# A change to a kernel

A Trainium2 kernel in raw Bass. Each change is traced through the code before it is run; then its result is given, and at the end why.

## The inputs

The reference program's inputs, by name, type and shape:

~~~text
x: float32 [8, 100, 256]
ctx_512: float32 [8, 1444, 64]
L0_xattn_Wq: float32 [256, 256]
L0_xattn_Wkv_expand: float32 [512, 64]
L0_xattn_Wout: float32 [256, 256]
L0_ffn_router_w: float32 [8, 256]
L0_ffn_gate_up_proj: float32 [8, 256, 1024]
L0_ffn_down_proj: float32 [8, 512, 256]
L0_ffn_shared_gate_w: float32 [256, 512]
L0_ffn_shared_up_w: float32 [256, 512]
L0_ffn_shared_down_w: float32 [512, 256]
L1_xattn_Wq: float32 [2048, 256]
L1_xattn_w_kc_q: float32 [16, 128, 192]
L1_xattn_w_kc_kv: float32 [16, 128, 64]
L1_xattn_W_qr: float32 [16, 192, 64]
L1_xattn_W_kr: float32 [16, 64, 64]
L1_xattn_Wo: float32 [256, 2048]
L1_ffn_w_gate: float32 [1024, 256]
L1_ffn_w_up: float32 [1024, 256]
L1_ffn_w_down: float32 [256, 1024]
L1_ffn_ln_weight: float32 [1024]
~~~

## The kernel

This version passes the check below. Parts that the changes do not touch are left out, as marked.

~~~python
from contextlib import ExitStack
import concourse.bass as bass
from concourse import mybir
F32 = mybir.dt.float32
F32R = mybir.dt.float32r
BF16 = mybir.dt.bfloat16
I32 = mybir.dt.int32
ALU = mybir.AluOpType
ACT = mybir.ActivationFunctionType
AX = mybir.AxisListType
B, S, D = 8, 100, 256
T = B * S
HT = T // 2
DC = D // 128
LC, CD = 1444, 64
# ... lines 16 to 19 left out
NE, FI = 8, 512
FM = FI // 128
QK, QB, RD = 128, 192, 64
KT = 12
KP = -(-LC // KT)
KL = LC - (KP - 1) * KT
# ... lines 26 to 30 left out
F1 = 1024
FC = F1 // 128
SLOTS = NG * KT
# ... lines 34 to 46 left out
ROTATE_SLOT = (4, 5, 7, 8, 10, 11)
LN_EPS, RMS_EPS, Q_EPS, Q_MAX = 1e-5, 1e-6, 1e-5, 127.0
ROUND = 12582912.0
MASKED = -1e30
# ... lines 51 to 58 stand in the diff
def key_start(t):
    return t * KP if t <= KL else KL * KP + (t - KL) * (KP - 1)
def m_rows(i):
# ... lines 62 to 67 left out
def build(nc, x, ctx_in, wq0, wkv0, wout0, router, gate_up, down, sh_gate, sh_up, sh_down,
          wq1, kcq, kckv, wqr, wkr, wo1, fg, fu, fd, lnw, rope_q, rope_kc, rope_ks, out):
    with ExitStack() as ctx:
        def sem(name):
            return ctx.enter_context(nc.semaphore(name))
# ... lines 73 to 75 left out
        cursor = [0]
        def size_of(shape, dt):
            n = 2 if dt == BF16 else 4
            for d in shape[1:]:
                n *= d
            return -(-n // 32) * 32
        def place(name, shape, dt=F32):
            at = cursor[0]
            cursor[0] += size_of(shape, dt)
            assert cursor[0] <= total, (name, cursor[0])
            return nc.alloc_sbuf_tensor_at(name, shape, dt, offset=slab_at + at)
        x_sb = place("x_sb", [S, B, D])
# ... lines 88 to 95 left out
        wgT = place("wgT", [128, DC, F1], BF16)
        wuT = place("wuT", [128, DC, F1], BF16)
        wdT = place("wdT", [128, FC, D], BF16)
        wmean = place("wmean", [128, 3])
        wcol = place("wcol", [128, 3])
        wsum = place("wsum", [128, 3])
        winv = place("winv", [128, 3])
        stats = place("stats", [S, B, 6])
        mv = place("mv", [S, B, 2])
        veps = place("veps", [S, B])
        rstd = place("rstd", [S, B])
# ... lines 107 to 109 left out
        slot = place("slot", [S, B], I32)
        owner = place("owner", [S, NT], I32)
        mx0 = [place(f"mx0_{i}", [S, NH]) for i in range(2)]
        rec0 = place("rec0", [S, NH])
        ones = place("ones", [128, CD])
# ... lines 115 to 131 left out
        cursor[0] = after_fixed
# ... lines 133 to 135 left out
        fw = place("fw", [128, 2 * F1])
        after_fw = cursor[0]
        fq = [place(f"fq{i}", [128, 2 * F1], BF16) for i in range(3)]
        end_2 = cursor[0]
        cursor[0] = after_fixed
        kv = [place(f"kv{i}", [KP, KT, 2 * CD + 1], F32R) for i in range(2)]
# ... lines 142 to 148 left out
        assert cursor[0] <= after_qb
        cursor[0] -= 2 * size_of([S, D], F32)
# ... lines 151 to 158 left out
        before_t = place("before_t", [S, NT, NE])
        owner_f = place("owner_f", [S, NT])
        slot_f = place("slot_f", [S, B])
        assert cursor[0] <= after_qb
        cursor[0] = after_qb
        kv += [place(f"kv{i}", [KP, KT, 2 * CD + 1], F32R) for i in range(2, KV_BUF)]
        ctu = place("ctu", [128, GQ])
        ct = place("ct", [128, GQ])
        lnw_b = place("lnw_b", [S, F1])
        sums = [place(f"sums{i}", [CD + 1, HT]) for i in range(2)]
        end_3 = cursor[0]
        after_stage = max(end_1, end_2, end_3)
        cursor[0] = after_stage
        xnT = place("xnT", [128, DC, T])
# ... lines 173 to 175 left out
        ctx0T = place("ctx0T", [CD, T])
        ctx0 = place("ctx0", [S, B, CD])
        cursor[0] = max(cursor[0], after_stage + 3 * size_of([128, DC, T], F32))
# ... lines 179 to 181 left out
        qT = place("qT", [128, NG, T])
        kT = place("kT", [128, NG, T])
        vaug = place("vaug", [S, B, NH, HS])
        sm = [place(f"sm{i}", [S, NH, S]) for i in range(2)]
        turned_once = cursor[0]
# ... lines 187 to 189 left out
        cursor[0] = turned_once
# ... lines 191 to 193 left out
        cursor[0] = after_fw
# ... lines 195 to 197 left out
        cursor[0] = after_stage + size_of([128, DC, T], F32)
        sgu = place("sgu", [128, DC, 2, FI])
        sdn = place("sdn", [128, FM, D])
# ... lines 201 to 208 stand in the diff
        xsT = [place(f"xsT{i}", [128, DC, TR]) for i in range(2)]
        xs = [place(f"xs{i}", [TR, D]) for i in range(XBUF)]
        tri = place("tri", [S, S])
# ... lines 212 to 217 stand in the diff
        ys_dram = nc.dram_tensor("ys_scratch", [NT * TR, D], F32, kind="Internal").ap()
        cursor[0] = after_stage
        khl = [place(f"khl{i}", [128, LC], F32R) for i in range(2)]
# ... lines 221 to 235 left out
        sg1 = place("sg1", [S, F1])
        h1 = place("h1", [S, F1])
        hq = place("hq", [S, F1], BF16)
        hqT = place("hqT", [128, FC, S], BF16)
        inv = [place(f"inv{i}", [S, HG]) for i in range(2)]
        ps = ctx.enter_context(nc.psum_tensor("ps", [128, 8, 512], F32))
# ... lines 242 to 244 left out
        ld_e = [sem(f"ld_e{i}") for i in range(EBUF)]
        ld_xs = [sem(f"ld_xs{i}") for i in range(XBUF)]
# ... lines 247 to 249 left out
        ld_rk, ld_lnw = sem("ld_rk"), sem("ld_lnw")
        set_up, pool_step = sem("set_up"), sem("pool_step")
        dve_step = sem("dve_step")
        var_ready, rstd_ready, xn_ready = sem("var_ready"), sem("rstd_ready"), sem("xn_ready")
        w_turned, w_kept = sem("w_turned"), sem("w_kept")
        proj_done, proj_kept_a, proj_kept_v = sem("proj_done"), sem("proj_kept_a"), sem("proj_kept_v")
        st_turned, st_kept, st_product, st_product_kept = (
            sem("st_turned"), sem("st_kept"), sem("st_product"), sem("st_product_kept"))
        qb_product, qb_kept_a, qb_kept_v = sem("qb_product"), sem("qb_kept_a"), sem("qb_kept_v")
        w_abs, w_mean, w_scaled = sem("w_abs"), sem("w_mean"), sem("w_scaled")
        fq_turned, fq_kept = sem("fq_turned"), sem("fq_kept")
        s0_done, s0_masked, s0_max, s0_shifted, s0_exp = (
            sem("s0_done"), sem("s0_masked"), sem("s0_max"), sem("s0_shifted"), sem("s0_exp"))
        vaug_set, vT_kept, v_turned = sem("vaug_set"), sem("vT_kept"), sem("v_turned")
        p0_turned, p0_kept_a, p0_kept_v = sem("p0_turned"), sem("p0_kept_a"), sem("p0_kept_v")
        pv0_done, ao_ready, o0_turned, o0_kept, out0_done, x1_ready = (
            sem("pv0_done"), sem("ao_ready"), sem("o0_turned"), sem("o0_kept"), sem("out0_done"), sem("x1_ready"))
        var2_ready, rstd2_ready, xn2_ready, xn2_turned, xn2_kept = (
            sem("var2_ready"), sem("rstd2_ready"), sem("xn2_ready"), sem("xn2_turned"), sem("xn2_kept"))
# ... lines 269 to 275 stand in the diff
            sem("xs_turned"), sem("xsT_kept"), sem("t_gate"), sem("t_up"), sem("t_silu"), sem("hT_ready"),
            sem("t_down"), sem("ys_kept"))
        ys_stored = [sem(f"ys_stored{i}") for i in range(2)]
        x2_ready = sem("x2_ready")
        var3_ready, rstd3_ready, xn3_ready, x3_turned, x3_kept = (
            sem("var3_ready"), sem("rstd3_ready"), sem("xn3_ready"), sem("x3_turned"), sem("x3_kept"))
# ... lines 282 to 304 left out
        def load_shared(sp):
            sp.dma_start(sgu[:, :, 0, :], sh_gate.rearrange("(c p) n -> p c n", p=128)).then_inc(ld_sh, 16)
            sp.dma_start(sgu[:, :, 1, :], sh_up.rearrange("(c p) n -> p c n", p=128)).then_inc(ld_sh, 16)
            sp.dma_start(sdn[:, :, :], sh_down.rearrange("(m p) n -> p m n", p=128)).then_inc(ld_sh, 16)
# ... lines 309 to 314 stand in the diff
        def load_slots(sp, t):
            if t >= XBUF:
                sp.wait_ge(xs_turned, t - XBUF + 1)
            sp.dma_start(xs[t % XBUF][:, :], xs_dram[TR * t:TR * t + TR, :]).then_inc(ld_xs[t % XBUF], 16)
# ... lines 319 to 321 left out
        def load_ternary(sp, i):
            if i:
                sp.wait_ge(w_scaled, i)
            dst = fw[:, :].rearrange("p (r n) -> p r n", r=2 if i == 2 else FC)
            sp.dma_start(dst, (fg, fu, fd)[i].rearrange("(r p) n -> p r n", p=128)).then_inc(ld_f[i], 16)
        def load_keys(sp, b):
            if b >= 2:
                sp.wait_ge(kv_ready, KT // 2 * (b - 1))
            c = craw[b % 2]
            sp.dma_start(c[0:KP - 1, :, :], ctx_in[b, 0:(KP - 1) * KT, :].rearrange("(p t) d -> p t d", t=KT)).then_inc(ld_craw[b % 2], 16)
            sp.dma_start(c[KP - 1:KP, 0:KL, :], ctx_in[b, (KP - 1) * KT:LC, :].rearrange("(p t) d -> p t d", t=KL)).then_inc(ld_craw[b % 2], 16)
# ... lines 333 to 336 left out
        def _(sp):
            sp.dma_start(x_sb[:, :, :], x.rearrange("b s d -> s b d")).then_inc(ld_x, 16)
# ... lines 339 to 349 left out
            sp.dma_start(xs_dram.rearrange("(t p) d -> p t d", p=TR),
                         zero[:, :].unsqueeze(1).to_broadcast([TR, NT, D])).then_inc(xs_cleared, 16)
# ... lines 352 to 356 left out
            load_ternary(sp, 0)
            sp.wait_ge(qb_product, NH)
            for dst, src in ((ropekc, rope_kc), (ropeks, rope_ks)):
                sp.dma_start(dst[0:KP - 1, :, :], src[0:(KP - 1) * KT, :].rearrange("(p t) d -> p t d", t=KT)).then_inc(ld_rk, 16)
                sp.dma_start(dst[KP - 1:KP, 0:KL, :], src[(KP - 1) * KT:LC, :].rearrange("(p t) d -> p t d", t=KL)).then_inc(ld_rk, 16)
# ... lines 362 to 381 stand in the diff
                sp.wait_ge(m_kept, b + 1)
                if b >= 2:
                    sp.wait_ge(s_done, SLOTS * (b - 1))
# ... lines 385 to 397 left out
        def rotate_keys(pool, step, b, j):
            c, k = craw[b % 2], kv[b % KV_BUF]
            h = CD // 2
            r, t = slice(0, key_rows(2 * j)), slice(2 * j, 2 * j + 2)
            if j == 0:
                pool.wait_ge(ld_craw[b % 2], 32 * (b // 2 + 1))
                if b >= KV_BUF:
                    pool.wait_ge(pv_done, SLOTS * (b - KV_BUF + 1))
            nc.gpsimd.tensor_tensor(kcos[r, :, :], c[r, t, :], ropekc[r, t, :], ALU.mult)
            nc.gpsimd.tensor_tensor(ksin[r, :, 0:h], c[r, t, h:CD], ropeks[r, t, 0:h], ALU.mult)
            step(nc.gpsimd.tensor_tensor(ksin[r, :, h:CD], c[r, t, 0:h], ropeks[r, t, h:CD], ALU.mult))
            step(nc.gpsimd.tensor_tensor(kraw[r, :, :], kcos[r, :, :], ksin[r, :, :], ALU.add))
            step(nc.gpsimd.tensor_copy(k[r, t, CD:2 * CD], kraw[r, :, :]))
            nc.gpsimd.tensor_tensor(k[r, t, 0:CD], kraw[r, :, :], k[r, t, CD:2 * CD].bitcast(F32), ALU.subtract)\
                .then_inc(kv_ready, 1)
            pool.wait_ge(kv_ready, KT // 2 * b + j + 1)
        def norm_x4(pool, power, b):
            pool.wait_ge(var4_ready, b + 1)
            power(rstd4[:, :], veps4[:, :], S).then_inc(rstd4_ready, 1)
        def norm_h(pool, power, b):
            pool.wait_ge(varh_ready, b + 1)
            power(rstdh[:, :], vh[:, :], S).then_inc(rstdh_ready, 1)
        @block.gpsimd
        def _(pool):
            steps = [0]
            def step(ins):
                steps[0] += 1
                ins.then_inc(pool_step, 1)
                pool.wait_ge(pool_step, steps[0])
            def power(dst, src, rows):
                return nc.gpsimd.tensor_tensor(dst, src, mhalf[0:rows, 0:src.shape[1]], ALU.pow)
# ... lines 429 to 433 left out
            nc.gpsimd.memset(ones[:, :], 1.0).then_inc(set_up, 1)
# ... lines 435 to 444 left out
            for t in range(NT):
# ... lines 446 to 455 left out
            power(rstd[:, :], veps[:, :], S).then_inc(rstd_ready, 1)
# ... lines 457 to 459 left out
            for i in range(B + 2):
                if i < B:
                    pool.wait_ge(s0_max, i + 1)
                    nc.gpsimd.tensor_tensor(sm[i % 2][:, :, :], sm[i % 2][:, :, :],
                                            mx0[i % 2][:, :].unsqueeze(2).to_broadcast([S, NH, S]),
                                            ALU.subtract).then_inc(s0_shifted, 1)
                if i >= 2:
                    b = i - 2
                    pool.wait_ge(var2_ready, b + 1)
                    power(rstd[:, b:b + 1], veps[:, b:b + 1], S).then_inc(rstd2_ready, 1)
            pool.wait_ge(xs_cleared, 16)
            pool.wait_ge(slot_ready, 1)
            for b in range(B):
                nc.gpsimd.indirect_dma_start(xs_dram, bass.IndirectOffsetOnAxis(ap=slot[:, b:b + 1], axis=0),
                                             xn[:, b, :], None).then_inc(scattered, 16)
            pool.wait_ge(qb_product, NH)
# ... lines 476 to 503 stand in the diff
                    pool.wait_ge(ph_ready, k + 1)
                    if k >= PS_BUF:
                        pool.wait_ge(pv_done, k - PS_BUF + 1)
                    r = slice(0, key_rows(k % KT))
                    nc.gpsimd.tensor_tensor(pl[k % PS_BUF][r, :], pt[k % PT_BUF][r, :], ph[k % PS_BUF][r, :].bitcast(F32),
                                            ALU.subtract).then_inc(pl_ready, 1)
                    if b and s == X4_SLOT:
                        pool.wait_ge(pl_ready, k + 1)
                        norm_x4(pool, power, b - 1)
                    if b and s == H_NORM_SLOT:
                        pool.wait_ge(pl_ready, k + 1)
                        norm_h(pool, power, b - 1)
                    if b + 2 < B and s in ROTATE_SLOT:
                        rotate_keys(pool, step, b + 2, ROTATE_SLOT.index(s))
            pool.wait_ge(pl_ready, SLOTS * B)
            norm_x4(pool, power, B - 1)
            norm_h(pool, power, B - 1)
        @block.tensor
        def _(pe):
            mm, turn = nc.tensor.matmul, nc.tensor.transpose
# ... lines 524 to 565 left out
            for n in range(2):
                pe.wait_ge(w_kept, 8 + 2 * n)
                for g in range(NG):
# ... lines 569 to 574 left out
                    mm(o[:, 0:HT], wkT[:, g, :], ctx0T[:, HT * n:HT * n + HT], start=True, stop=True).then_inc(proj_done, 1)
                    job += 1
            for b in range(B):
                o = proj_bank()
                mm(o[0:S, 0:D], ctx0T[:, S * b:S * b + S], wvT[:, :], start=True, stop=True).then_inc(proj_done, 1)
# ... lines 580 to 637 left out
            for step in range(B + 3):
# ... lines 639 to 694 left out
                if 2 <= step <= B + 1:
# ... lines 696 to 699 left out
                    for c in range(DC):
                        last = mm(ps[0:S, 7, 0:D], oT[:, c, :], woutT[:, c, :], start=c == 0, stop=c == DC - 1)
# ... lines 702 to 715 left out
            def rank_tokens():
# ... lines 717 to 719 left out
                mm(ps[0:S, 7, ROUTE_AT:ROUTE_AT + B * NE], tri[:, :], flat, start=True, stop=False)
                for d in range(1, B):
                    mm(ps[0:S, 7, ROUTE_AT + NE * d:ROUTE_AT + NE * B], ones[0:S, 0:1].to_broadcast([S, S]),
                       flat[:, 0:NE * (B - d)], start=False, stop=d == B - 1)
                for b in range(B):
                    last = mm(ps[0:S, 7, TOTAL_AT:TOTAL_AT + NE], ones[0:S, 0:1].to_broadcast([S, S]), eq[:, b, :],
# ... lines 726 to 728 left out
            for k in range(2 * FM):
                n, m = k // FM, k % FM
                if k >= 2:
                    pe.wait_ge(hs_ready, k - 1)
                for a, done in ((0, sg_done), (1, su_done)):
                    for c in range(DC):
                        last = mm(ps[:, 2 * (k % 2) + a, 0:HT], sgu[:, c, a, 128 * m:128 * m + 128],
                                  xnT[:, c, HT * n:HT * n + HT], start=c == 0, stop=c == DC - 1)
# ... lines 737 to 756 stand in the diff
            def expert_in(t, a):
                if a == 0:
                    pe.wait_ge(xsT_kept, t + 1)
                    pe.wait_ge(ld_e[t % EBUF], 32 * (t // EBUF + 1))
                    if t >= 2:
                        pe.wait_ge(hT_ready, t - 1)
                    else:
                        pe.wait_ge(hs_ready, 2 * FM)
                for m in range(FM):
                    for c in range(DC):
                        last = mm(ps[:, 2 * (t % 2) + a, TR * m:TR * m + TR],
                                  egu[t % EBUF][:, c, FI * a + 128 * m:FI * a + 128 * m + 128], xsT[t % 2][:, c, :],
                                  start=c == 0, stop=c == DC - 1)
                last.then_inc(t_up if a else t_gate, 1)
            def expert_out(t):
                pe.wait_ge(hT_ready, t + 1)
# ... lines 773 to 776 left out
                for m in range(FM):
                    last = mm(ps[:, 6 + t % 2, 0:D], hT[t % 2][:, m, :], edn[t % EBUF][:, m, :], start=m == 0, stop=m == FM - 1)
                last.then_inc(t_down, 1)
            turn_slots(0)
            for t in range(NT):
                expert_in(t, 0)
                expert_in(t, 1)
                if t + 1 < NT:
# ... lines 785 to 798 stand in the diff
                    if i < 2:
                        part = src[:, j, 128 * half:128 * half + 128]
                    else:
# ... lines 802 to 808 stand in the diff
                    last = turn(ps[:, 4, S * c:S * c + S], xn3[:, 128 * c:128 * c + 128], ident[0:S, 0:S])
                last.then_inc(x3_turned, 1)
            def q_big(b, g):
# ... lines 812 to 815 left out
                for i in range(HG):
                    h = HG * g + i
                    for c in range(DC):
                        mm(ps[:, 4, S * i:S * i + S], wqb[:, c, h, 0:128], x3T[:, c, :], start=c == 0, stop=c == DC - 1)
                for i in range(HG // 2):
                    h = HG * g + 2 * i
                    for c in range(DC):
                        last = mm(ps[:, 5, S * i:S * i + S], wqt[:, c, h:h + 2, :].rearrange("p h q -> p (h q)"),
                                  x3T[:, c, :], start=c == 0, stop=c == DC - 1)
                last.then_inc(qbig_done, 1)
            def q_latent(b, g):
# ... lines 827 to 832 left out
                for i in range(HG):
                    h = HG * g + i
                    for j in range(3):
                        last = mm(ps[0:CD, 6, S * i:S * i + S], amat[:, h, j, :],
                                  xyz[k % 2][:, j, i, :], start=j == 0, stop=j == 2)
                last.then_inc(q_done, 1)
            def turn_keys(b, j):
                pe.wait_ge(kv_ready, KT // 2 * b + 2 * j + 2)
# ... lines 841 to 844 left out
                for t in range(4 * j, 4 * j + 4):
                    at = key_start(t) - key_start(4 * j)
                    last = turn(ps[:, 7, at:at + key_rows(t)], kv[b % KV_BUF][0:key_rows(t), t, 0:2 * CD].bitcast(F32),
                                ident[0:key_rows(t), 0:key_rows(t)])
                last.then_inc(k_turned, 1)
            def max_tile(b, i):
# ... lines 851 to 857 left out
                for n in range(3):
                    if before >= 0:
                        pe.wait_ge(m_reduced, 3 * before + n + 1)
                    mm(ps[0:w, max_bank(b, i) + n, 0:MN], qh[b % 2][:, 128 * i:128 * i + w],
# ... lines 862 to 877 left out
            def values(k):
# ... lines 879 to 887 left out
                mm(bank[0:CD + 1, :], w[r, t, CD:2 * CD + 1], lo[r, :], start=False, stop=t == KT - 1).then_inc(pv_done, 1)
# ... lines 889 to 905 left out
            def attention_out(b):
# ... lines 907 to 909 left out
                for h in range(GH):
                    last = mm(ps[0:S, 6, 0:D], ct[:, S * h:S * h + S], bmat[:, h, :], start=h == 0, stop=h == GH - 1)
# ... lines 912 to 922 left out
            def gate_and_up(b, half):
# ... lines 924 to 926 left out
                else:
                    pe.wait_ge(xq_kept, b + 1)
                    pe.wait_ge(x3_ready, b + 1)
                    for n in range(2):
                        for c in range(DC):
                            last = mm(ps[0:S, 5 + n, :], xqT[:, c, :], wgT[:, c, 512 * n:512 * n + 512],
                                      start=c == 0, stop=c == DC - 1)
                    last.then_inc(g_done, 1)
                for c in range(DC):
                    last = mm(ps[0:S, 4, :], xqT[:, c, :], wuT[:, c, 512 * half:512 * half + 512],
# ... lines 937 to 945 left out
            def ffn_down(b):
                pe.wait_ge(hq_kept, b + 1)
                maxima_read(b, DOWN_SLOT)
                for f in range(FC):
                    last = mm(ps[0:S, 5, 0:D], hqT[:, f, :], wdT[:, f, :], start=f == 0, stop=f == FC - 1)
                last.then_inc(down1_done, 1)
            def feed_forward_read(b, s):
                if s > XQ_SLOT:
                    pe.wait_ge(xq_kept, b + 1)
                if s > GU_SLOT[1]:
                    pe.wait_ge(h1_part, 2 * b + 2)
                if s > HQ_SLOT:
# ... lines 958 to 972 stand in the diff
            max_tile(0, 1)
            q_big(0, 3)
            max_tile(0, 2)
# ... lines 976 to 981 left out
            for b in range(B):
# ... lines 983 to 985 left out
                for s in range(SLOTS):
# ... lines 987 to 990 left out
                    if (b or s >= KT) and s % KT == TURN_AT:
                        turn_sums(NG * b + s // KT - 1)
                    if (b or s >= KT) and s % KT == SPREAD_AT:
                        spread_sums(NG * b + s // KT - 1)
                    if b + 1 < B:
                        if s == X_SLOT:
                            turn_x3(b + 1)
                        if s in BIG_SLOT:
                            q_big(b + 1, BIG_SLOT.index(s))
                        if s in LAT_SLOT:
                            q_latent(b + 1, LAT_SLOT.index(s))
                    if b + 1 < B and s in KEY_SLOT:
                        turn_keys(b + 1, KEY_SLOT.index(s))
                    if b:
# ... lines 1005 to 1008 left out
                        if s in GU_SLOT:
                            gate_and_up(b - 1, GU_SLOT.index(s))
# ... lines 1011 to 1014 left out
                    if b + 1 < B:
                        if s in M_SLOT:
                            if b:
                                feed_forward_read(b - 1, s)
                            max_tile(b + 1, M_SLOT.index(s))
# ... lines 1020 to 1033 left out
        def _(act):
# ... lines 1035 to 1116 left out
            for k in range(2 * FM):
                act.wait_ge(sg_done, k + 1)
                if k >= 2:
                    act.wait_ge(hs_ready, k - 1)
                nc.scalar.activation(sg[k % 2][:, 0:HT], ps[:, 2 * (k % 2), 0:HT], ACT.Silu).then_inc(sh_silu, 1)
            def keep_slots(t):
# ... lines 1123 to 1125 left out
                keep(xsT[t % 2][:, :, :].rearrange("p c q -> p (c q)"), ps[:, 4 + t % 2, 0:DC * TR]).then_inc(xsT_kept, 1)
# ... lines 1127 to 1132 left out
            for t in range(NT):
                act.wait_ge(t_gate, t + 1)
                if t >= 2:
                    act.wait_ge(hT_ready, t - 1)
                else:
                    act.wait_ge(hs_ready, 2 * FM)
                nc.scalar.activation(sg[t % 2][:, :], ps[:, 2 * (t % 2), :], ACT.Silu).then_inc(t_silu, 1)
                if t + 1 < NT:
                    keep_slots(t + 1)
# ... lines 1142 to 1148 stand in the diff
                if i < 2:
                    last = keep((wgT, wuT)[i][:, half, :], o)
                else:
                    last = keep(wdT[:, 4 * half:4 * half + 4, :].rearrange("p f n -> p (f n)"), o)
                last.then_inc(fq_kept, 1)
# ... lines 1154 to 1177 left out
            def keep_context(q):
                act.wait_ge(pv_done, KT * (q + 1))
# ... lines 1180 to 1199 left out
            def turn_hq(b):
                act.wait_ge(hq_turned, b + 1)
                o = ps[:, 4, :].bitcast(BF16)
# ... lines 1203 to 1211 stand in the diff
            for b in range(B):
                for s in range(SLOTS):
                    k = SLOTS * b + s
# ... lines 1215 to 1219 left out
                    rows = key_rows(k % KT)
                    nc.scalar.activation(pt[k % PT_BUF][0:rows, :], ps[0:rows, k % 2, 0:HT], ACT.Exp)
                    nc.scalar.activation(ph[k % PS_BUF][0:rows, :], ps[0:rows, k % 2, 0:HT], ACT.Exp).then_inc(ph_ready, 1)
                    if b + 1 < B:
                        if s == X_SLOT:
                            keep_x3(b + 1)
                        if s in KEY_SLOT:
                            keep_keys(b + 1, KEY_SLOT.index(s))
                        if s in LAT_SLOT:
                            keep_q(b + 1, LAT_SLOT.index(s))
                    if (b or s >= KT) and s % KT == KEEP_AT:
                        keep_context(NG * b + s // KT - 1)
# ... lines 1232 to 1248 left out
        def _(dve):
            steps = [0]
            tt, ts, stt = nc.vector.tensor_tensor, nc.vector.tensor_scalar, nc.vector.scalar_tensor_tensor
            def step(ins):
                steps[0] += 1
                ins.then_inc(dve_step, 1)
                dve.wait_ge(dve_step, steps[0])
            dve.wait_ge(ld_x, 16)
            for b in range(B):
                last = nc.vector.bn_stats(stats[:, b, :], x_sb[:, b, :])
            step(last)
            for b in range(B):
                last = nc.vector.bn_aggr(mv[:, b, :], stats[:, b, :])
            step(last)
            dve.wait_ge(set_up, SET_UP)
            ts(veps[:, :], mv[:, :, 1], LN_EPS, None, ALU.add).then_inc(var_ready, 1)
            dve.wait_ge(rstd_ready, 1)
            for b in range(B):
                ts(xn[:, b, :], x_sb[:, b, :], mv[:, b, 0:1], rstd[:, b:b + 1], ALU.subtract, ALU.mult).then_inc(xn_ready, 1)
# ... lines 1268 to 1283 left out
            for s in range(B + 3):
                if s < B:
# ... lines 1286 to 1289 left out
                    tt(m[:, :, :].rearrange("p (i g) k -> p i g k", i=HG),
                       ps[0:S, 0:HG, 0:HT].rearrange("p i (g k) -> p i g k", g=NG),
                       mask[:, :].unsqueeze(1).unsqueeze(1).to_broadcast([S, HG, NG, S]), ALU.add).then_inc(s0_masked, 1)
# ... lines 1293 to 1306 left out
                if 2 <= s <= B + 1:
                    b = s - 2
                    dve.wait_ge(out0_done, b + 1)
                    tt(x_sb[:, b, :], x_sb[:, b, :], ps[0:S, 7, 0:D], ALU.add).then_inc(x1_ready, 1)
                    dve.wait_ge(x1_ready, b + 1)
                    step(nc.vector.bn_stats(stats[:, b, :], x_sb[:, b, :]))
                    step(nc.vector.bn_aggr(mv[:, b, :], stats[:, b, :]))
                    ts(veps[:, b:b + 1], mv[:, b, 1:2], LN_EPS, None, ALU.add).then_inc(var2_ready, 1)
                    dve.wait_ge(rstd2_ready, b + 1)
                    ts(xn[:, b, :], x_sb[:, b, :], mv[:, b, 0:1], rstd[:, b:b + 1], ALU.subtract, ALU.mult).then_inc(xn2_ready, 1)
                if 1 <= s <= B:
# ... lines 1318 to 1322 left out
                    step(nc.vector.reciprocal(rec0[:, :], o[:, :, HD]))
                    tt(ao[:, :].rearrange("p (h d) -> p h d", d=HD), o[:, :, 0:HD],
                       rec0[:, :].unsqueeze(2).to_broadcast([S, NH, HD]), ALU.mult).then_inc(ao_ready, 1)
            dve.wait_ge(logits_done, 1)
            lg = ps[0:S, 6, LG_AT:LG_AT + B * NE].rearrange("p (b e) -> p b e", e=NE)
            def over(v):
                return v.unsqueeze(2).to_broadcast([S, B, NE])
            nc.vector.tensor_reduce(top[:, :], lg, AX.X, ALU.max).then_inc(top_ready, 1)
            dve.wait_ge(top_ready, 1)
            step(tt(eq[:, :, :], lg, over(top[:, :]), ALU.is_equal))
            step(tt(cand[:, :, :], eq[:, :, :], order[:, :].unsqueeze(1).to_broadcast([S, B, NE]), ALU.mult))
            step(nc.vector.tensor_reduce(pick[:, :], cand[:, :, :], AX.X, ALU.max))
            tt(eq[:, :, :], cand[:, :, :], over(pick[:, :]), ALU.is_equal).then_inc(oh_ready, 1)
            dve.wait_ge(gate_ready, 1)
            for b in range(B):
                ts(xn[:, b, :], xn[:, b, :], gatev[:, b:b + 1], None, ALU.mult)
# ... lines 1339 to 1341 left out
            step(tt(over_n[:, :, :], total.unsqueeze(2).to_broadcast([S, NE, NTE]),
                    step_j[:, :].unsqueeze(1).to_broadcast([S, NE, NTE]), ALU.is_gt))
            step(nc.vector.tensor_reduce(need[:, :], over_n[:, :, :], AX.X, ALU.add))
            step(tt(begin_part[:, :, :], need[:, :].unsqueeze(1).to_broadcast([S, NE, NE]), ahead[:, :, :], ALU.mult))
            step(nc.vector.tensor_reduce(begin[:, :], begin_part[:, :, :], AX.X, ALU.add))
            step(tt(cand[:, :, :], rank, begin[:, :].unsqueeze(1).to_broadcast([S, B, NE]), ALU.add))
            step(tt(cand[:, :, :], cand[:, :, :], eq[:, :, :], ALU.mult))
            step(nc.vector.tensor_reduce(slot_f[:, :], cand[:, :, :], AX.X, ALU.add))
            nc.vector.tensor_copy(slot[:, :], slot_f[:, :]).then_inc(slot_ready, 1)
            step(stt(end[:, :], need[:, :], float(TR), begin[:, :], ALU.mult, ALU.add))
            step(tt(before_t[:, :, :], end[:, :].unsqueeze(1).to_broadcast([S, NT, NE]),
                    step_t[:, :].unsqueeze(2).to_broadcast([S, NT, NE]), ALU.is_le))
            step(nc.vector.tensor_reduce(owner_f[:, :], before_t[:, :, :], AX.X, ALU.add))
            ts(owner[:, :], owner_f[:, :], float(NE - 1), None, ALU.min).then_inc(owner_ready, 1)
            def weight_sum(i):
# ... lines 1357 to 1369 stand in the diff
                dve.wait_ge(su_done, k + 1)
# ... lines 1371 to 1382 stand in the diff
                if t >= 2:
# ... lines 1384 to 1406 stand in the diff
            def rope(b, g):
                k = NG * b + g
                dve.wait_ge(qbig_done, k + 1)
# ... lines 1410 to 1412 left out
                for j in range(2):
                    tt(o[:, j, :, :], ps[:, 4, 0:HT].rearrange("p (i q) -> p i q", i=HG),
                       ropeq[:, j, :].unsqueeze(1).to_broadcast([128, HG, S]), ALU.mult)
                for j in range(2):
                    for a in range(2):
                        last = tt(o[CD * j:CD * j + CD, 2, a:HG:2, :],
                                  ps[CD * a:CD * a + CD, 5, 0:HT // 2].rearrange("p (i q) -> p i q", i=HG // 2),
                                  ropeq[CD * a:CD * a + CD, 2 + j, :].unsqueeze(1).to_broadcast([CD, HG // 2, S]), ALU.mult)
                last.then_inc(rope_done, 1)
            def low_q(b, g):
# ... lines 1423 to 1425 left out
                tt(ql[b % 2][0:CD, cols], ps[0:CD, 6, 0:HT], qh[b % 2][0:CD, cols].bitcast(F32), ALU.subtract).then_inc(q_lo, 1)
# ... lines 1427 to 1439 left out
            def invert_sums(q):
# ... lines 1441 to 1443 left out
                nc.vector.reciprocal(inv[q % 2][:, :], ps[0:S, 7, 0:HG]).then_inc(sums_inverted, 1)
            def divide(q):
# ... lines 1446 to 1451 left out
                tt(ct[p, cols], ctu[p, cols], ps[p, 7, 0:HT], ALU.mult).then_inc(c_ready, 1)
            def residual(b):
                dve.wait_ge(o_done, b + 1)
                tt(x_sb[:, b, :], x_sb[:, b, :], ps[0:S, 6, 0:D], ALU.add).then_inc(x3_ready, 1)
                dve.wait_ge(x3_ready, b + 1)
                step(nc.vector.bn_stats(stats4[:, :], x_sb[:, b, :]))
                step(nc.vector.bn_aggr(mv4[:, :], stats4[:, :]))
                ts(veps4[:, :], mv4[:, 1:2], LN_EPS, None, ALU.add).then_inc(var4_ready, 1)
            def quantise_x(b):
# ... lines 1461 to 1464 left out
                step(ts(xn4[:, :], x_sb[:, b, :], mv4[:, 0:1], rstd4[:, 0:1], ALU.subtract, ALU.mult))
                step(nc.vector.tensor_reduce(qsc[:, 4:5], xn4[:, :], AX.X, ALU.max, apply_absolute_value=True))
                step(ts(qsc[:, 4:5], qsc[:, 4:5], Q_EPS, None, ALU.max))
                step(nc.vector.reciprocal(qsc[:, 5:6], qsc[:, 4:5]))
                step(ts(qsc[:, 5:6], qsc[:, 5:6], Q_MAX, None, ALU.mult))
                step(ts(xn4[:, :], xn4[:, :], qsc[:, 5:6], ROUND, ALU.mult, ALU.add))
                ts(qsc[:, 2:3], qsc[:, 4:5], 1.0 / Q_MAX, wmean[0:S, 0:1], ALU.mult, ALU.mult)
                ts(qsc[:, 3:4], qsc[:, 4:5], 1.0 / Q_MAX, wmean[0:S, 1:2], ALU.mult, ALU.mult)
                ts(xq[:, :], xn4[:, :], ROUND, Q_MAX, ALU.subtract, ALU.min).then_inc(xq_ready, 1)
            def hidden(b, half):
# ... lines 1475 to 1477 left out
                stt(h1[:, cols], ps[0:S, 4, :], qsc[:, 3:4], sg1[:, cols], ALU.mult, ALU.mult).then_inc(h1_part, 1)
            def hidden_norm(b):
                dve.wait_ge(h1_square, b + 1)
                ts(vh[:, :], ssq[:, 0:1], 1.0 / F1, RMS_EPS, ALU.mult, ALU.add).then_inc(varh_ready, 1)
# ... lines 1482 to 1487 stand in the diff
                    step(ts(qsc[:, 6:7], qsc[:, 6:7], Q_EPS, None, ALU.max))
                    step(nc.vector.reciprocal(qsc[:, 7:8], qsc[:, 6:7]))
                    step(ts(qsc[:, 7:8], qsc[:, 7:8], Q_MAX, None, ALU.mult))
                    step(ts(qsc[:, 0:1], qsc[:, 6:7], 1.0 / Q_MAX, wmean[0:S, 2:3], ALU.mult, ALU.mult))
                elif part == 2:
                    step(ts(h1[:, :], h1[:, :], qsc[:, 7:8], ROUND, ALU.mult, ALU.add))
                else:
                    if b:
                        dve.wait_ge(hq_turned, b)
                    ts(hq[:, :], h1[:, :], ROUND, Q_MAX, ALU.subtract, ALU.min).then_inc(hq_ready, 1)
            def result(b):
                dve.wait_ge(down1_done, b + 1)
# ... lines 1500 to 1508 stand in the diff
            dve.wait_ge(tails_set, 2)
            rope(0, 2)
            reduce_max(0, 0)
# ... lines 1512 to 1521 left out
            norm_x3(1)
            for b in range(B):
                for s in range(SLOTS):
                    if (b or s >= KT) and s % KT == TURN_AT:
                        invert_sums(NG * b + s // KT - 1)
                    if (b or s >= KT) and s % KT == SPREAD_AT:
                        divide(NG * b + s // KT - 1)
                    if b + 1 < B:
                        if s in BIG_SLOT:
                            rope(b + 1, BIG_SLOT.index(s))
                        if s in LAT_SLOT:
                            low_q(b + 1, LAT_SLOT.index(s))
                    if b:
# ... lines 1535 to 1538 left out
                        if s in GU_SLOT:
                            hidden(b - 1, GU_SLOT.index(s))
                        if s == SQ_SLOT:
                            hidden_norm(b - 1)
                        if s in QH_SLOT:
                            quantise_h(b - 1, QH_SLOT.index(s))
                        if s == DOWN_SLOT:
                            result(b - 1)
                    if b + 1 < B and s in M_SLOT:
                        reduce_max(b + 1, M_SLOT.index(s))
                        if s == M_SLOT[-1]:
                            join_max(b + 1)
                    if s == MX_SLOT and b + 2 < B:
                        norm_x3(b + 2)
# ... lines 1553 to 1559 left out
            for part in range(4):
                quantise_h(B - 1, part)
# ... lines 1562 to 1567 left out
        return np.repeat(np.sin(f), 2, axis=-1), np.repeat(np.cos(f), 2, axis=-1)
# ... lines 1569 to 1599 left out
~~~

## The check

Each version is built for the chip and then run in the instruction-level simulator with its race detector on. The run must end, and the outputs must be finite and agree with the reference within bounds. A version can fail by a data race, a semaphore race, a deadlock, NaN or inf, wrong values, a read of memory that it has not written, or a refusal by the build. The simulator fills memory that was never written with NaN and refuses most reads of bytes that still belong to an earlier tile.

## Change 1, to the kernel above

~~~diff
--- before.py
+++ after.py
@@ -51,8 +51,10 @@
 TR = 128
 NT = NE + (T - NE) // TR
 NTE = -(-T // TR)
-EBUF, XBUF = 3, 3
+EBUF, XBUF = 4, 3
+MEAN_AT = (0, 6, 10)
 PT_BUF, PS_BUF = 3, 4
+FIRST = 3
 KV_BUF = 3
 def key_rows(t):
     return KP if t < KL else KP - 1
@@ -201,8 +203,8 @@
         cursor[0] = after_stage + 3 * size_of([128, DC, T], F32)
         ysb = [place(f"ysb{i}", [TR, D]) for i in range(2)]
         cursor[0] += size_of([128, DC, NE], F32) + size_of([S, B, D], F32)
-        egu = [place(f"egu{i}", [128, DC, 2 * FI]) for i in range(EBUF)]
-        edn = [place(f"edn{i}", [128, FM, D]) for i in range(EBUF)]
+        egu = [place(f"egu{i}", [128, DC, 2 * FI]) for i in range(EBUF - 1)]
+        edn = [place(f"edn{i}", [128, FM, D]) for i in range(EBUF - 1)]
         hs = place("hs", [128, FM, T])
         sg = [place(f"sg{i}", [128, FM * TR]) for i in range(2)]
         hT = [place(f"hT{i}", [128, FM, TR]) for i in range(2)]
@@ -212,6 +214,10 @@
         step_j = place("step_j", [S, NTE])
         step_t = place("step_t", [S, NT])
         ahead = place("ahead", [S, NE, NE])
+        cursor[0] = after_stage
+        egu += [place(f"egu{EBUF - 1}", [128, DC, 2 * FI])]
+        edn += [place(f"edn{EBUF - 1}", [128, FM, D])]
+        assert cursor[0] <= after_stage + size_of([128, DC, T], F32) + size_of([128, DC, 2, FI], F32)
         cursor[0] = after_stage - size_of([128, D], F32)
         zero = place("zero", [128, D])
         xs_dram = nc.dram_tensor("xs_scratch", [NT * TR, D], F32, kind="Internal").ap()
@@ -269,7 +275,7 @@
         logits_done, top_ready, gate_ready, oh_ready = (
             sem("logits_done"), sem("top_ready"), sem("gate_ready"), sem("oh_ready"))
         ranked, owner_ready, slot_ready = sem("ranked"), sem("owner_ready"), sem("slot_ready")
-        scattered, gathered = sem("scattered"), sem("gathered")
+        scattered, gathered = sem("scattered"), [sem(f"gathered{b}") for b in range(B)]
         sg_done, su_done, sh_silu, hs_ready, sd_done, x_shared = (
             sem("sg_done"), sem("su_done"), sem("sh_silu"), sem("hs_ready"), sem("sd_done"), sem("x_shared"))
         xs_turned, xsT_kept, t_gate, t_up, t_silu, hT_ready, t_down, ys_kept = (
@@ -309,6 +315,8 @@
         def load_expert(sp, t):
             if t >= EBUF:
                 sp.wait_ge(t_down, t - EBUF + 1)
+            elif t == EBUF - 1:
+                sp.wait_ge(su_done, 2 * FM)
             e = sp.value_load(owner[0:1, t:t + 1], min_val=0, max_val=NE - 1)
             sp.dma_start(egu[t % EBUF][:, :, :], gate_up[bass.ds(e, 1)].rearrange("a (c p) n -> p (a c) n", p=128)).then_inc(ld_e[t % EBUF], 16)
             sp.dma_start(edn[t % EBUF][:, :, :], down[bass.ds(e, 1)].rearrange("a (m p) n -> p (a m) n", p=128)).then_inc(ld_e[t % EBUF], 16)
@@ -362,20 +370,20 @@
             load_keys(sp, 0)
             load_keys(sp, 1)
             sp.wait_ge(owner_ready, 1)
-            for t in range(EBUF):
+            for t in range(EBUF - 1):
                 load_expert(sp, t)
             sp.wait_ge(scattered, 16 * B)
             for t in range(XBUF):
                 load_slots(sp, t)
-            load_ternary(sp, 1)
+            load_expert(sp, EBUF - 1)
             for t in range(NT):
                 if t + XBUF < NT:
                     load_slots(sp, t + XBUF)
                 if t + EBUF < NT:
                     load_expert(sp, t + EBUF)
                 store_slots(sp, t)
-                if t == 1:
-                    load_ternary(sp, 2)
+                if t in (4, 8):
+                    load_ternary(sp, t // 4)
             sp.wait_ge(fq_turned, 6)
             sp.dma_start(lnw_b[:, :], lnw.rearrange("(a n) -> a n", a=1).to_broadcast([S, F1])).then_inc(ld_lnw, 16)
             for b in range(B):
@@ -476,28 +484,28 @@
             for i in range(2):
                 step(nc.gpsimd.memset(kv[i][:, :, 2 * CD:2 * CD + 1].bitcast(F32), 1.0))
             pool.wait_ge(ld_rk, 64)
-            for i in range(3):
-                if i:
-                    for j in range(KT // 2):
-                        rotate_keys(pool, step, i - 1, j)
-                pool.wait_ge(w_abs, i + 1)
-                nc.gpsimd.partition_all_reduce(wsum[:, i:i + 1], wcol[:, i:i + 1], 128,
-                                               bass.bass_isa.ReduceOp.add).then_inc(w_mean, 1)
+            for i in range(2):
+                for j in range(KT // 2):
+                    rotate_keys(pool, step, i, j)
             pool.wait_ge(scattered, 16 * B)
             for i in range(2):
                 pool.wait_ge(ys_stored[i], 16 * (NT // 2))
             for b in range(B):
                 nc.gpsimd.indirect_dma_start(xn[:, b, :], None, ys_dram,
-                                             bass.IndirectOffsetOnAxis(ap=slot[:, b:b + 1], axis=0)).then_inc(gathered, 16)
-            pool.wait_ge(var3_ready, 1)
-            power(rstd[:, :], veps[:, :], S).then_inc(rstd3_ready, 1)
-            pool.wait_ge(fq_turned, 6)
-            for i in range(2, KV_BUF):
-                step(nc.gpsimd.memset(kv[i][:, :, 2 * CD:2 * CD + 1].bitcast(F32), 1.0))
+                                             bass.IndirectOffsetOnAxis(ap=slot[:, b:b + 1], axis=0)).then_inc(gathered[b], 16)
+                if b == FIRST:
+                    pool.wait_ge(var3_ready, 1)
+                    power(rstd[:, 0:1], veps[:, 0:1], S).then_inc(rstd3_ready, 1)
+            pool.wait_ge(var3_ready, B)
+            power(rstd[:, 1:B], veps[:, 1:B], S).then_inc(rstd3_ready, 1)
+            pool.wait_ge(sd_done, B)
             for i in range(2):
                 step(nc.gpsimd.memset(nm3[:, :, :], 0.0))
                 nc.gpsimd.memset(kh1[i][CD:CD + 1, :].bitcast(F32), 1.0).then_inc(tails_set, 1)
                 pool.wait_ge(tails_set, i + 1)
+            pool.wait_ge(fq_turned, 6)
+            for i in range(2, KV_BUF):
+                step(nc.gpsimd.memset(kv[i][:, :, 2 * CD:2 * CD + 1].bitcast(F32), 1.0))
             for b in range(B):
                 for s in range(SLOTS):
                     k = SLOTS * b + s
@@ -737,20 +745,25 @@
                     last.then_inc(done, 1)
                 if k == 0:
                     rank_tokens()
-            for b in range(B):
-                pe.wait_ge(hs_ready, FM * (b // 4 + 1))
+            def shared_out(b):
                 if b >= 2:
                     pe.wait_ge(x_shared, b - 1)
+                else:
+                    pe.wait_ge(hT_ready, NT)
                 for m in range(FM):
-                    last = mm(ps[0:S, 4 + b % 2, 0:D], hs[:, m, S * b:S * b + S], sdn[:, m, :],
+                    last = mm(ps[0:S, 2 + b % 2, 0:D], hs[:, m, S * b:S * b + S], sdn[:, m, :],
                               start=m == 0, stop=m == FM - 1)
                 last.then_inc(sd_done, 1)
+            def mean_weight(i):
+                pe.wait_ge(w_abs, i + 1)
+                if i:
+                    pe.wait_ge(w_scaled, i)
+                mm(ps[:, 5, 2 * D - 4:2 * D - 3], ones[:, 0:1].to_broadcast([128, 128]), wcol[:, i:i + 1], start=True, stop=True)\
+                    .then_inc(w_mean, 1)
             def turn_slots(t):
                 pe.wait_ge(ld_xs[t % XBUF], 16 * (t // XBUF + 1))
                 if t >= 2:
                     pe.wait_ge(xsT_kept, t - 1)
-                else:
-                    pe.wait_ge(x_shared, B)
                 for c in range(DC):
                     last = turn(ps[:, 4 + t % 2, TR * c:TR * c + TR], xs[t % XBUF][:, 128 * c:128 * c + 128], ident[:, :])
                 last.then_inc(xs_turned, 1)
@@ -785,14 +798,19 @@
                     turn_slots(t + 1)
                 if t:
                     expert_out(t - 1)
+                if t in MEAN_AT:
+                    pe.wait_ge(xsT_kept, t + 1)
+                    mean_weight(MEAN_AT.index(t))
             expert_out(NT - 1)
-            for n in range(6):
+            for b in range(B):
+                shared_out(b)
+            def turn_ternary(n):
                 i, half = n // 2, n % 2
                 pe.wait_ge(w_scaled, i + 1)
                 if n >= 4:
                     pe.wait_ge(fq_kept, n - 3)
-                else:
-                    pe.wait_ge(hT_ready, NT)
+                elif n >= 2:
+                    pe.wait_ge(x_shared, B)
                 o = ps[:, n % 4, :].bitcast(BF16)
                 src = fq[i][:, :].rearrange("p (r n) -> p r n", r=2 if i == 2 else FC)
                 for j in range(8):
@@ -802,7 +820,6 @@
                         part = src[:, j % 2, 128 * (4 * half + j // 2):128 * (4 * half + j // 2) + 128]
                     last = turn(o[:, 128 * j:128 * j + 128], part, ident_bf[:, :])
                 last.then_inc(fq_turned, 1)
-            pe.wait_ge(fq_kept, 6)
             def turn_x3(b):
                 pe.wait_ge(xn3_ready, b + 1)
                 for c in range(DC):
@@ -958,15 +975,21 @@
                     pe.wait_ge(hq_kept, b + 1)
                 if s > DOWN_SLOT:
                     pe.wait_ge(y_ready, b + 1)
-            pe.wait_ge(x2_ready, B)
             turn_keys(0, 0)
             turn_x3(0)
             q_big(0, 0)
+            turn_ternary(0)
+            turn_ternary(1)
             turn_keys(0, 1)
             q_big(0, 1)
+            turn_ternary(2)
+            turn_ternary(3)
             q_latent(0, 0)
             turn_keys(0, 2)
+            turn_ternary(4)
+            turn_ternary(5)
             pe.wait_ge(tails_set, 2)
+            pe.wait_ge(fq_kept, 6)
             q_big(0, 2)
             max_tile(0, 0)
             q_latent(0, 1)
@@ -1142,7 +1165,7 @@
                 if t:
                     keep_out(t - 1)
             keep_out(NT - 1)
-            for n in range(6):
+            def keep_ternary(n):
                 i, half = n // 2, n % 2
                 act.wait_ge(fq_turned, n + 1)
                 o = ps[:, n % 4, :].bitcast(BF16)
@@ -1203,9 +1226,16 @@
                 keep(hqT[:, :, :].rearrange("p f q -> p (f q)"), o[:, 0:FC * S]).then_inc(hq_kept, 1)
             keep_keys(0, 0)
             keep_x3(0)
+            keep_ternary(0)
+            keep_ternary(1)
             keep_keys(0, 1)
+            keep_ternary(2)
+            keep_ternary(3)
+            act.wait_ge(x2_ready, B)
             keep_q(0, 0)
             keep_keys(0, 2)
+            keep_ternary(4)
+            keep_ternary(5)
             for g in range(1, NG):
                 keep_q(0, g)
             keep_max(0)
@@ -1357,13 +1387,16 @@
                 dve.wait_ge(ld_f[i], 16)
                 nc.vector.tensor_reduce(wcol[:, i:i + 1], fw[:, :], AX.X, ALU.add, apply_absolute_value=True)\
                   .then_inc(w_abs, 1)
-            def quantise_weight(i):
-                dve.wait_ge(w_mean, i + 1)
-                step(ts(wmean[:, i:i + 1], wsum[:, i:i + 1], 1.0 / (F1 * D), Q_EPS, ALU.mult, ALU.max))
-                step(nc.vector.reciprocal(winv[:, i:i + 1], wmean[:, i:i + 1]))
-                step(ts(fw[:, :], fw[:, :], winv[:, i:i + 1], 1.0, ALU.mult, ALU.min))
-                step(ts(fw[:, :], fw[:, :], -1.0, ROUND, ALU.max, ALU.add))
-                ts(fq[i][:, :], fw[:, :], ROUND, None, ALU.subtract).then_inc(w_scaled, 1)
+            def quantise_weight(i, part):
+                if part == 0:
+                    dve.wait_ge(w_mean, i + 1)
+                    step(ts(wmean[:, i:i + 1], ps[:, 5, 2 * D - 4:2 * D - 3], 1.0 / (F1 * D), Q_EPS, ALU.mult, ALU.max))
+                    step(nc.vector.reciprocal(winv[:, i:i + 1], wmean[:, i:i + 1]))
+                    step(ts(fw[:, :], fw[:, :], winv[:, i:i + 1], 1.0, ALU.mult, ALU.min))
+                elif part == 1:
+                    step(ts(fw[:, :], fw[:, :], -1.0, ROUND, ALU.max, ALU.add))
+                else:
+                    ts(fq[i][:, :], fw[:, :], ROUND, None, ALU.subtract).then_inc(w_scaled, 1)
             for k in range(2 * FM):
                 n, m = k // FM, k % FM
                 dve.wait_ge(sh_silu, k + 1)
@@ -1371,12 +1404,6 @@
                 tt(hs[:, m, HT * n:HT * n + HT], sg[k % 2][:, 0:HT], ps[:, 2 * (k % 2) + 1, 0:HT], ALU.mult).then_inc(hs_ready, 1)
                 if k == 0:
                     weight_sum(0)
-                if k == 3:
-                    quantise_weight(0)
-            weight_sum(1)
-            for b in range(B):
-                dve.wait_ge(sd_done, b + 1)
-                tt(x_sb[:, b, :], x_sb[:, b, :], ps[0:S, 4 + b % 2, 0:D], ALU.add).then_inc(x_shared, 1)
             for t in range(NT):
                 dve.wait_ge(t_silu, t + 1)
                 dve.wait_ge(t_up, t + 1)
@@ -1384,23 +1411,23 @@
                     dve.wait_ge(t_down, t - 1)
                 tt(hT[t % 2][:, :, :].rearrange("p m q -> p (m q)"), sg[t % 2][:, :], ps[:, 2 * (t % 2) + 1, :], ALU.mult)\
                     .then_inc(hT_ready, 1)
-                if t == 3:
-                    weight_sum(2)
-                if t in (0, 5):
-                    quantise_weight(2 if t else 1)
-            dve.wait_ge(gathered, 16 * B)
-            dve.wait_ge(x_shared, B)
-            for b in range(B):
+                for i in range(3):
+                    if 0 <= t - MEAN_AT[i] - 1 < 3:
+                        quantise_weight(i, t - MEAN_AT[i] - 1)
+                if t + 1 in MEAN_AT[1:]:
+                    weight_sum(MEAN_AT.index(t + 1))
+            def second_residual(b):
+                tt(x_sb[:, b, :], x_sb[:, b, :], ps[0:S, 2 + b % 2, 0:D], ALU.add).then_inc(x_shared, 1)
+            def third_input(b):
+                dve.wait_ge(gathered[b], 16)
+                dve.wait_ge(x_shared, b + 1)
                 tt(x_sb[:, b, :], x_sb[:, b, :], xn[:, b, :], ALU.add).then_inc(x2_ready, 1)
                 dve.wait_ge(x2_ready, b + 1)
-                last = nc.vector.bn_stats(stats[:, b, :], x_sb[:, b, :])
-            step(last)
-            for b in range(B):
-                last = nc.vector.bn_aggr(mv[:, b, :], stats[:, b, :])
-            step(last)
-            ts(veps[:, :], mv[:, :, 1], LN_EPS, None, ALU.add).then_inc(var3_ready, 1)
-            dve.wait_ge(rstd3_ready, 1)
+                step(nc.vector.bn_stats(stats[:, b, :], x_sb[:, b, :]))
+                step(nc.vector.bn_aggr(mv[:, b, :], stats[:, b, :]))
+                ts(veps[:, b:b + 1], mv[:, b, 1:2], LN_EPS, None, ALU.add).then_inc(var3_ready, 1)
             def norm_x3(b):
+                dve.wait_ge(rstd3_ready, 2 if b else 1)
                 if b:
                     dve.wait_ge(x3_turned, b)
                 ts(xn3[:, :], x_sb[:, b, :], mv[:, b, 0:1], rstd[:, b:b + 1], ALU.subtract, ALU.mult).then_inc(xn3_ready, 1)
@@ -1482,6 +1509,7 @@
             def quantise_h(b, part):
                 if part == 0:
                     dve.wait_ge(rstdh_ready, b + 1)
+                    dve.wait_ge(ld_lnw, 16)
                     step(stt(h1[:, :], h1[:, :], rstdh[:, 0:1], lnw_b[:, :], ALU.mult, ALU.mult))
                 elif part == 1:
                     step(nc.vector.tensor_reduce(qsc[:, 6:7], h1[:, :], AX.X, ALU.max, apply_absolute_value=True))
@@ -1500,9 +1528,15 @@
                 if b >= 2:
                     dve.wait_ge(y_stored[b % 2], 16 * (b // 2))
                 stt(y[b % 2][:, :], ps[0:S, 5, 0:D], qsc[:, 0:1], x_sb[:, b, :], ALU.mult, ALU.add).then_inc(y_ready, 1)
-            norm_x3(0)
+            for b in range(B):
+                dve.wait_ge(sd_done, b + 1)
+                second_residual(b)
+                if b:
+                    third_input(b - 1)
+                if b == FIRST:
+                    norm_x3(0)
+            third_input(B - 1)
             dve.wait_ge(ld_const, 16)
-            dve.wait_ge(ld_lnw, 16)
             rope(0, 0)
             rope(0, 1)
             low_q(0, 0)
~~~

### Trace

1. The diff, hunk by hunk.
 - Constants: EBUF 3 to 4, MEAN_AT = (0, 6, 10), FIRST = 3.
 - Placement: egu[0..2] and edn[0..2] stay. egu[3] and edn[3] go to `after_stage`, over xnT and sgu.
 - Semaphores: `gathered` becomes eight.
 - `load_expert` gains a su_done wait for t = 3. The sync queue loads expert 3 early, and ternary weights 1 and 2 after stores 4 and 8.
 - Pool: no partition_all_reduce, one gather semaphore per b, rstd in two parts, a wait on sd_done, later kv[2] memset.
 - PE: `shared_out` in banks 2 and 3 after the experts, `mean_weight` in bank 5 column 508, `turn_ternary` interleaved in banks 0 to 3.
 - ACT: `keep_ternary` interleaved, x2_ready wait added.
 - DVE: quantisation in three parts reading PSUM bank 5, shared residual moved late, per-b norm input, ld_lnw wait moved.

2. Space of egu[3]. egu takes 2·1024·4 = 8192 bytes and edn 4·256·4 = 4096, together 12288. xnT takes 2·800·4 = 6400 and sgu 8192, together 14592. The new assert holds and sdn, which starts at 14592, is untouched. Who still reads xnT or sgu? The eight gate/up groups do; `sp.wait_ge(su_done, 2 * FM)` covers all eight, because matmuls complete in order. That closes.

3. Expert ring. NT = 8 + 792//128 = 14. Expert 4 reuses egu[0] after `t_down` 1, and PE waits ld_e[0] ≥ 64 for it. Expert 13 reuses slot 1 after t_down 10, with ld_e[1] ≥ 128. Loads of successive experts into one slot are separated by t_down, so no two experts' loads in flight share a semaphore. Closed.

4. Ternary schedule, DVE against sync. weight_sum(0) runs at k = 0. Parts for i = 0 run at t = 1, 2, 3, so w_scaled reaches 1 at t = 3. The sync queue at t = 4 then loads weight 1, and DVE waits for ld_f[1] at t = 5 after issuing hT_ready 6. Store 4 needs expert_out(4), which needs hT_ready 5, already given. For i = 1 the parts run at t = 7, 8, 9, weight_sum(2) follows at t = 9 in that same trip, and load 2 waits for w_scaled 2, issued just before. Expert 9 was loaded at sync trip 5 and slots 9 at trip 6. For i = 2 the parts run at 11, 12, 13. No cycle. The two fw rewrites are each stepped before the next read.

5. The new matmul's operands: `ones[:, 0:1].to_broadcast([128, 128])` is SBUF fp32 set in full by Pool before use; wcol is complete at w_abs. Output is one fp32 column, 508, in bank 5. DVE reads one PSUM input. Legal. Transposes write columns 0 to 255, so the value's bytes survive.

6. Is bank 5 quiet when `mean_weight` writes it? PE trip t = 0 issues expert_in(0, 0), expert_in(0, 1), then `turn_slots(t + 1)`, which is turn_slots(1). That writes `ps[:, 4 + t % 2, ...]` with t = 1, bank 5. Next comes `pe.wait_ge(xsT_kept, t + 1)`, xsT_kept ≥ 1, which is keep_slots(0), the reader of bank 4. Then the matmul writes bank 5. The reader of bank 5 is ACT's keep_slots(1), `ps[:, 4 + t % 2, 0:DC * TR]`, which raises xsT_kept to 2.

7. Does anything else order them? `mean_weight(0)` also waits w_abs 1, raised by DVE long before. ACT's keep_slots(1) follows silu(0) and turn_slots(1); neither is after the mean matmul, nor does PE wait for the copy. At t = 6, turn_slots(7) is bank 5 and the wait is for 7, keep_slots(6). expert_out(5) asks hT_ready 6, a product that does not depend on keep_slots(7). w_scaled 1 came at DVE trip 3. At t = 10, turn_slots(11) is bank 5 again and the wait is for 11. All three trips leave an ACT read and a PE write of bank 5, all four quadrants, unordered. The Trainium skill's PSUM page states that two engines on one bank and quadrant at once collide even at disjoint columns, and asks for guards by bank.

8. The DVE side of that bank. `quantise_weight(0, 0)` reads `ps[:, 5, 2 * D - 4:2 * D - 3]` at DVE trip 1 after hT_ready 2. PE at trip 2 needs only hT_ready 1 for expert_in(2), then turn_slots(3) writes bank 5 after xsT_kept 2. turn_slots waits for nothing raised by the DVE read. keep_slots(1) and keep_slots(3) on ACT are likewise unordered with it. So a second conflict of the same kind stands here, and it recurs for i = 1 and 2.

9. The late shared path. shared_out(0) waits for hT_ready 14, so banks 2 and 3 are free of DVE; ACT's silu reads precede those products. shared_out(b) for b ≥ 2 waits x_shared b − 1, the reader of its bank. Ternary groups 0 and 1 use banks 0 and 1, free by the same hT wait; groups 2 and 3 wait x_shared 8; groups 4 and 5 wait fq_kept 1 and 2. Closed.

10. Does FIRST create a cycle? Pool issues gathers 0 to 3, then waits var3_ready 1. DVE at b = 1 runs third_input(0), which needs gathered[0] and x_shared 1, both available. At b = 3 it runs third_input(2), with gathered[2] issued, and norm_x3(0) waits rstd3_ready 1. Pool then issues gathers 4 to 7. var3_ready 8 follows third_input(7), and norm_x3(1) waits rstd3_ready 2. The rstd and veps columns of the two powers are disjoint. No cycle.

11. Later interleaving. PE waits tails_set 2 after ternary group 5; Pool raises it after sd_done 8, without needing fq_turned. ACT reaches keep_ternary(5) after keep_keys(0, 2), both fed by earlier PE work. lnw_b is waited for before its first use in quantise_h. xn3 is written at b = 3 while shared_out still reads sdn and hs; where xn3 lies is in omitted lines, so nothing is concluded. ysb reuse is safe: PE's turn_keys(0, 0) follows x_shared 6, which follows gathered[3], hence all stores.

12. Weighing. Memory, rings, operand rules and wait cycles close. The fault met first is bank 5 at expert trip 0: the mean matmul against ACT's keep_slots(1), then the DVE read against turn_slots(3). The bytes are disjoint, so finite values could survive if only bytes were compared; with conflicts counted by bank, the forecast is a PSUM bank race.

Verdict before the run: it fails with a data race (chance of passing: 27 in 100).

### Result

The version failed with a data race.

~~~text
PsumBankConflict: PSUM bank conflict (core 0): Activation READ(ps) and the earlier PE WRITE(ps) both use PSUM bank 5, partitions 0-31, and nothing orders them: the earlier instruction is PE instruction #795 and engine Activation is only synchronized with PE instructions through #794.
Prior Instruction I-3545 :  PE Matmult wait:S[w_abs]>=1 out=[dt.float32@ps_set+3068:[[4096, 128], [1, 1]]] in=[dt.float32@wcol_62_set:[[3, 128], [1, 1]], dt.float32@ones_77_set:[[64, 128], [0, 128]]] start_tensor_calc=True stop_tensor_calc=True tile_size=(128, 128) tile_position=(0, 0)  update:S[w_mean]++1
Current Instruction I-10028 : ACT Activation wait:S[xs_turned]>=2 out=[dt.float32@xsT1_168_set:[[256, 128], [1, 256]]] in=[dt.float32@ps_set+2560:[[4096, 128], [1, 256]], 0, 1, 0] func=ActivationFunctionType.Copy  update:S[xsT_kept]++1
~~~

## Trying a fix

Steps 6 and 7 found this: Prior I-3545, PE #795, is `mean_weight(0)` writing bank 5 at w_mean, and Current I-10028 is ACT's `keep_slots(1)` copy with xs_turned>=2, synchronized with PE only through #794. The wait must reach xsT_kept `t + 2`; step 8's DVE read needs a semaphore before `turn_slots(t + 3)`.

~~~diff
--- before.py
+++ after.py
@@ -264,4 +264,5 @@
         qb_product, qb_kept_a, qb_kept_v = sem("qb_product"), sem("qb_kept_a"), sem("qb_kept_v")
         w_abs, w_mean, w_scaled = sem("w_abs"), sem("w_mean"), sem("w_scaled")
+        mean_read = sem("mean_read")
         fq_turned, fq_kept = sem("fq_turned"), sem("fq_kept")
         s0_done, s0_masked, s0_max, s0_shifted, s0_exp = (
@@ -762,4 +763,6 @@
                     .then_inc(w_mean, 1)
             def turn_slots(t):
+                if t - 3 in MEAN_AT:
+                    pe.wait_ge(mean_read, MEAN_AT.index(t - 3) + 1)
                 pe.wait_ge(ld_xs[t % XBUF], 16 * (t // XBUF + 1))
                 if t >= 2:
@@ -800,5 +803,5 @@
                     expert_out(t - 1)
                 if t in MEAN_AT:
-                    pe.wait_ge(xsT_kept, t + 1)
+                    pe.wait_ge(xsT_kept, t + 2)
                     mean_weight(MEAN_AT.index(t))
             expert_out(NT - 1)
@@ -1391,5 +1394,6 @@
                 if part == 0:
                     dve.wait_ge(w_mean, i + 1)
-                    step(ts(wmean[:, i:i + 1], ps[:, 5, 2 * D - 4:2 * D - 3], 1.0 / (F1 * D), Q_EPS, ALU.mult, ALU.max))
+                    ts(wmean[:, i:i + 1], ps[:, 5, 2 * D - 4:2 * D - 3], 1.0 / (F1 * D), Q_EPS, ALU.mult, ALU.max).then_inc(mean_read, 1)
+                    dve.wait_ge(mean_read, i + 1)
                     step(nc.vector.reciprocal(winv[:, i:i + 1], wmean[:, i:i + 1]))
                     step(ts(fw[:, :], fw[:, :], winv[:, i:i + 1], 1.0, ALU.mult, ALU.min))
~~~

Bank 5 now passes from `keep_slots(t + 1)` to the mean matmul, to the DVE read, to `turn_slots(t + 3)` at t = 0, 6 and 10. The added PE waits, for slots 3, 9 and 13, name a DVE read that needs only earlier PE trips, so no cycle appears. One semaphore is added. The main risk is a later fault hidden so far, such as the place of xn3 in left-out lines. Chance of passing: 76 in 100.

The patched version passed the check.

The run confirms that the check passes with both guards together; neither guard was run alone, and the patched version was not run on a chip. It cures the fault and keeps the whole change. The wait for xsT_kept `t + 2` holds back only the mean matmul: `expert_in(t + 1, 0)`, PE's next work after it, already waits for the same count.

## Why change 1 failed

The Trainium skill's PSUM page gives the deciding rule: guard by bank and quadrant, disjoint columns included. Before the change the sum over partitions was Pool's `partition_all_reduce` from wcol into wsum, both in SBUF, so banks 4 and 5 held only the transposed slots in the expert trips. By the same page a chip would be exposed too: overlapping accesses raise PSUM_COLLISION, and the reader can get wrong data. Nothing in the code keeps the two apart; whether they overlap in time was not tried on a chip.

The trace in hindsight. The trace's forecast was right; steps 6 and 7 decided it. Step 8 errs in one clause: "keep_slots(1) and keep_slots(3) on ACT are likewise unordered with it". `keep_slots(1)` is ordered before the DVE read at trip 1: `expert_in(1, 0)` waits for xsT_kept 2, and DVE waits for t_silu 2, which follows that gate product. `keep_slots(3)` is unordered, as said. The second fault of step 8, the DVE read against `turn_slots(3)`, holds in the code but no message reports it; the patched version removes it with mean_read. The doubt in step 12 is settled: conflicts are counted by bank. Step 11 left xn3's place open because its line is left out.

To carry over. When a small matmul result is put into unused columns of a PSUM bank that other engines use, check that every access by another engine to the same bank and quadrants is ordered against both the write and the read of the new value. Here that means that the bank's previous reader is waited for before the write, and that the bank's next writer waits for the new value's reader.
